# A change to a kernel

A Trainium2 kernel in raw Bass. Each change is traced through the code before it is run; then its result is given, and at the end why.

## The reference

~~~python
import numpy as np
import jax
import jax.numpy as jnp
def _softmax(x, axis=-1):
    return jax.nn.softmax(x, axis=axis)
def _gelu(x):
    return jax.nn.gelu(x, approximate=True)
def _silu(x):
    return jax.nn.silu(x)
def _sigmoid(x):
    return jax.nn.sigmoid(x)
def _layernorm(x, axis=-1, eps=1e-5):
    m = jnp.mean(x, axis=axis, keepdims=True)
    v = jnp.var(x, axis=axis, keepdims=True)
    return (x - m) / jnp.sqrt(v + eps)
def _scatter_add(tgt, idx, src, axis=0):
    return tgt.at[idx].add(src)
def _segment_sum(src, seg, n):
    return jax.ops.segment_sum(src, seg, n)
kernel_name = 'mk_adj_resnorm_d2_adj_128_08a8eb'
def setup_inputs(seed: int = 0):
    np.random.seed(seed)
    _w = jnp.asarray
    def _rec_inputs():
        import jax
        import jax.numpy as jnp
        _gk = jax.random.key(seed)
        x = -0.000929 + 1 * jax.random.normal(jax.random.fold_in(_gk, 1), (2708, 128), jnp.float32)
        _w = (1.0 + jnp.arange(2708, dtype=jnp.float32)) ** -0.5
        _w = _w / _w.mean()
        _pij = jnp.clip(0.00590842 * _w[:, None] * _w[None, :], 0.0, 1.0)
        _a = jax.random.uniform(jax.random.fold_in(_gk, 2), (2708, 2708)) < _pij
        _af = _a.astype(jnp.float32)
        adj = _af
        return x, adj
    x, adj = _rec_inputs()
    def _L0_gnn_setup():
        import jax, jax.numpy as jnp
        import numpy as np
        N, D = (8192, 128)
        EDGE_PROB = 0.005
        COS_EPS = 1e-08
        key = jax.random.key(seed)
        kx, ka = jax.random.split(key)
        x = jax.random.normal(kx, (N, D), dtype=jnp.float32)
        adj = (jax.random.uniform(ka, (N, N)) < EDGE_PROB).astype(jnp.float32)
        return {'t': jnp.float32(0.0), 'x': x, 'adj': adj, 'alpha': jnp.float32(0.5), 'beta': jnp.float32(1.0)}
    _L0_gnn_all = _L0_gnn_setup()
    _L0_gnn_in = {k: v for k, v in _L0_gnn_all.items() if k in ('t', 'alpha', 'beta', )}
    del _L0_gnn_all
    def _L1_gnn_setup():
        import jax, jax.numpy as jnp
        import numpy as np
        N_NODE = 4096
        N_FEA_IN = 128
        N_FEA_OUT = 128
        key = jax.random.key(seed)
        k_x, k_a, k_w, k_att = jax.random.split(key, 4)
        stdv_w = 1.0 / np.sqrt(N_FEA_OUT)
        stdv_a = 1.0 / np.sqrt(2 * N_FEA_OUT)
        X = jax.random.normal(k_x, (N_NODE, N_FEA_IN), dtype=jnp.float32)
        A = jax.random.uniform(k_a, (N_NODE, N_NODE), dtype=jnp.float32)
        W = jax.random.uniform(k_w, (N_FEA_IN, N_FEA_OUT), minval=-stdv_w, maxval=stdv_w, dtype=jnp.float32)
        a = jax.random.uniform(k_att, (1, 2 * N_FEA_OUT), minval=-stdv_a, maxval=stdv_a, dtype=jnp.float32)
        return {'X': X, 'A': A, 'W': W, 'a': a}
    _L1_gnn_all = _L1_gnn_setup()
    _L1_gnn_in = {k: v for k, v in _L1_gnn_all.items() if k in ('W', 'a', )}
    del _L1_gnn_all
    return {
        "x": x,
        "adj": adj,
        "L0_gnn_t": _L0_gnn_in["t"],
        "L0_gnn_alpha": _L0_gnn_in["alpha"],
        "L0_gnn_beta": _L0_gnn_in["beta"],
        "L1_gnn_W": _L1_gnn_in["W"],
        "L1_gnn_a": _L1_gnn_in["a"],
    }
def reference(x, adj, L0_gnn_t, L0_gnn_alpha, L0_gnn_beta, L1_gnn_W, L1_gnn_a):
    import jax
    import jax.numpy as jnp
    def _L0_gnn_ref(t, x, adj, alpha, beta):
        import jax, jax.numpy as jnp
        import numpy as np
        N, D = (8192, 128)
        EDGE_PROB = 0.005
        COS_EPS = 1e-08
        deg = jnp.clip(adj.sum(axis=1), 1.0)
        dis = deg ** (-0.5)
        adj_norm = dis[:, None] * adj * dis[None, :]
        diffusion = adj_norm @ x - x
        norms = jnp.maximum(jnp.linalg.norm(x, axis=-1), COS_EPS)
        sim = x @ x.T / (norms[:, None] * norms[None, :])
        attn = jax.nn.softmax(beta * sim * adj, axis=1)
        attn = jax.lax.stop_gradient(attn)
        return diffusion + jax.nn.sigmoid(alpha) * (attn @ x - x)
    def _L1_gnn_ref(X, A, W, a):
        import jax, jax.numpy as jnp
        import numpy as np
        N_NODE = 4096
        N_FEA_IN = 128
        N_FEA_OUT = 128
        XW = jnp.matmul(X, W)
        f = W.shape[1]
        s_col = jnp.matmul(XW, a[0, :f])
        s_row = jnp.matmul(XW, a[0, f:])
        Z1 = jax.nn.leaky_relu(s_row[:, None] + s_col[None, :], negative_slope=0.01)
        den = jnp.exp(Z1)
        num = jnp.matmul(A, den)
        att = jnp.where(num != 0, den / jnp.where(num != 0, num, 1.0), 0.0)
        H = jnp.matmul(A, jnp.matmul(att, XW))
        return H
    x = _layernorm(x + _L0_gnn_ref(L0_gnn_t, x, adj, L0_gnn_alpha, L0_gnn_beta), axis=-1)
    x = _layernorm(x + _L1_gnn_ref(x, adj, L1_gnn_W, L1_gnn_a), axis=-1)
    return x
_drawn_inputs = setup_inputs
def setup_inputs(seed=0):
    import zlib
    import numpy as np
    out = dict(_drawn_inputs(seed))
    spreads = {}
    factors = {}
    for name, (base, spread) in spreads.items():
        noise = np.random.default_rng([zlib.crc32(name.encode()), seed]).standard_normal(out[name].shape)
        drawn = base * np.exp(spread * noise) if base else spread * noise
        out[name] = jnp.asarray(drawn.astype(out[name].dtype))
    for name, factor in factors.items():
        out[name] = (out[name] * factor).astype(out[name].dtype)
    return out
~~~

## The kernel

This version passes the check below. Parts that the changes do not touch are left out, as marked.

~~~python
from contextlib import ExitStack
import concourse.bass as bass
from concourse import mybir
P = 128
N = 2708
T = 22
NP = T * P
D = 128
LAST = N - (T - 1) * P
CH = [(c * 452, min(452, N - c * 452)) for c in range(6)]
NC = len(CH)
GRP = [(g * 4, min(4, T - g * 4)) for g in range(6)]
PAIR = [(2 * g, 2) for g in range(T // 2)]
SL = [(0, 6), (6, 6), (12, 6), (18, 4)]
UNITS = [(jt, c) for jt in range(T) for c in range(NC)]
NU = len(UNITS)
XS = 1024.0
# ... lines 18 to 20 left out
EARLY = 11
# ... lines 22 to 30 left out
BETA_PLAIN = 16.0
LN_EPS = 1e-5
COS_EPS = 1e-8
ALU = mybir.AluOpType
ACT = mybir.ActivationFunctionType
AX = mybir.AxisListType
# ... lines 37 to 42 left out
class Waiting:
# ... lines 44 to 46 left out
    def wait_ge(self, sem, value):
        if value > self.met.get(id(sem), 0):
            self.met[id(sem)] = value
            self.eng.wait_ge(sem, value)
# ... lines 51 to 54 left out
class Chain:
    def __init__(self, sem):
        self.sem = sem
        self.n = 0
    def step(self, ins):
        self.n += 1
        ins.then_inc(self.sem, 1)
        return self.n
def rows_of(t):
    return P if t < T - 1 else LAST
def adj_resnorm2_kernel(nc, x, adjT, alpha, beta, W, a, rowk, out):
    with ExitStack() as ctx:
        def sb(name, shape, dt=F32):
            return ctx.enter_context(nc.sbuf_tensor(name, shape, dt))
        def sem(name):
            return ctx.enter_context(nc.semaphore(name))
# ... lines 71 to 75 left out
        X = sb("X", [P, NP])
        AO = sb("AO", [P, NP])
        XN = sb("XN", [P, NP])
# ... lines 79 to 83 left out
        flag = sb("flag", [1, 1], I32)
# ... lines 85 to 99 left out
        hc = RF[:, 0:2 * D].rearrange("p (q d) -> p q d", q=2)
# ... lines 101 to 105 left out
        racc = [RF[:, 1920 + 2 * T * q:1920 + 2 * T * (q + 1)].rearrange("p (q t) -> p q t", q=2) for q in range(2)]
        wk = RF[:, 2008:2008 + 6 * T].rearrange("p (q t) -> p q t", q=6)
        parts = RF[:, 2140:2140 + 3 * T // 2].bitcast(BF16).rearrange("p (q t) -> p q t", q=3)
# ... lines 109 to 115 stand in the diff
        ES = R1[:, 2 * NP:3 * NP]
        Elow = [R1[:, 3 * NP + q * RW // 2:3 * NP + (q + 1) * RW // 2].bitcast(BF16) for q in range(3)]
        xnh = XN[:, 0:NP // 2].bitcast(FP16)
        xnl = XN[:, NP // 2:NP].bitcast(FP16)
        xp = R1[:, 3 * NP:4 * NP].bitcast(FP16).rearrange("p (t c d) -> p t c d", t=T, c=2)
        xd3 = R1[:, 0:NP].rearrange("p (t d) -> p t d", t=T)
        XWs = X3
        rcb = R1[:, 0:2 * NP].rearrange("p (q n) -> p q n", q=2)
        rb = R1[:, 0:NP]
# ... lines 125 to 160 left out
        XWh = X[:, :].bitcast(BF16).rearrange("p (t d c) -> p t d c", t=T, c=2)
        YT = R1[:, 0:NP]
        xpY = R1[:, 2 * NP:3 * NP].bitcast(FP16).rearrange("p (t c d) -> p t c d", t=T, c=2)
        bcol, sig, eal = sm[:, 0:1], sm[:, 1:2], sm[:, 2:3]
        braw, araw = sm[:, 4:5], sm[:, 5:6]
        half, mhalf = sm[:, 7:8], sm[:, 8:9]
# ... lines 167 to 169 left out
        pm, top = sm[:, 16:17], sm[0:1, 17:18]
        up_x, down_x, up_y, down_y = (sm[:, q:q + 1] for q in range(18, 22))
        sq, nrm, rn, deg, dis, rs, rrs, scol, srow, cs, rsrt, wu, wl = (st[:, i, :] for i in range(13))
        onesf, rs4, selr = (ring[:, q, 0:P] for q in range(3))
        onesb = RF[:, 2180:2180 + P // 2].bitcast(BF16)
        baseN, pcol = nrm, sm[:, 12:13]
        c99, r01, isempty = rs, rrs, FR[:, 4216:4216 + T]
        stf, idxf = st[:, :, :].rearrange("p q t -> p (q t)"), idx[:, :, :].rearrange("p q t -> p (q t)")
        orow = ring[0:1, 5, 0:P]
# ... lines 179 to 194 stand in the diff
            sem(n) for n in ("s_logit", "s_z", "s_exp", "s_low", "s_esum", "s_gather", "s_deg", "s_degmax",
                             "s_aotA", "s_aotD"))
        s_maxl, s_maxz, s_maxT, s_maxo, s_zraw = (sem(n) for n in ("s_maxl", "s_maxz", "s_maxT", "s_maxo", "s_zraw"))
        s_pad, s_xp, s_rs, s_rsum, s_aoT, s_ao = (sem(n) for n in ("s_pad", "s_xp", "s_rs", "s_rsum", "s_aoT", "s_ao"))
        s_spread, s_tail, s_rstd, s_x1 = sem("s_spread"), sem("s_tail"), sem("s_rstd"), sem("s_x1")
        s_xs, s_wT, s_wE = sem("s_xs"), sem("s_wT"), sem("s_wE")
        s_x1T, s_x1Tc, s_rc, s_rcE, s_xw, s_xwc = (
            sem(n) for n in ("s_x1T", "s_x1Tc", "s_rc", "s_rcE", "s_xw", "s_xwc"))
        s_gset, s_rkset, s_ext, s_tie, s_less, s_diag, s_rowsum, s_rkmm, s_idx3, s_idxc = (
            sem(n) for n in ("s_gset", "s_rkset", "s_ext", "s_tie", "s_less", "s_diag", "s_rowsum", "s_rkmm",
                             "s_idx3", "s_idxc"))
        s_vals, s_ohl, s_perm = ([sem(f"{n}{k}") for k in "rc"] for n in ("s_vals", "s_ohl", "s_perm"))
        s_refmm, s_refs, s_wexp, s_w3, s_blocks = (
            sem(n) for n in ("s_refmm", "s_refs", "s_wexp", "s_w3", "s_blocks"))
        s_cdiag, s_cball, s_cbc, s_mask, s_win, s_winmm, s_zt, s_eexp, s_mkb, s_ehi, s_E, s_tabh, s_tab = (
            sem(n) for n in ("s_cdiag", "s_cball", "s_cbc", "s_mask", "s_win", "s_winmm", "s_zt", "s_eexp", "s_mkb",
                             "s_ehi", "s_E", "s_tabh", "s_tab"))
        s_denz, s_dene, s_denb = sem("s_denz"), sem("s_dene"), sem("s_denb")
        s_num, s_ln, s_z1, s_sub, s_att1, s_alo, s_y, s_xws = (
            sem(n) for n in ("s_num", "s_ln", "s_z1", "s_sub", "s_att1", "s_alo", "s_y", "s_xws"))
        s_empty, s_emptymm, s_rbm, s_erb, s_c99, s_ends = (
            sem(n) for n in ("s_empty", "s_emptymm", "s_rbm", "s_erb", "s_c99", "s_ends"))
        s_YTd, s_YTT, s_yhi, s_ylo, s_ysum = (sem(n) for n in ("s_YTd", "s_YTT", "s_yhi", "s_ylo", "s_ysum"))
        s_sumA, s_sumD, s_sel = (sem(n) for n in ("s_sumA", "s_sumD", "s_sel"))
        s_H, s_tail1, s_rstd1, s_fin = sem("s_H"), sem("s_tail1"), sem("s_rstd1"), sem("s_fin")
# ... lines 220 to 224 left out
        V, S, G, TE = nc.vector, nc.scalar, nc.gpsimd, nc.tensor
        CONST, ID_OK, PC_OK = 13, 2, 4
        SMALL = [(Wt[:, :], W), (ac, a), (kc[:, :], rowk),
                 (braw, beta.broadcast_to([P, 1])), (araw, alpha.broadcast_to([P, 1]))]
        W_IN = 16 * len(SMALL)
# ... lines 230 to 252 left out
        def moments(it):
            at = 12 + 3 * (it % 4)
            return ln[0:rows_of(it), at:at + 1], ln[0:rows_of(it), at + 1:at + 2], ln[0:rows_of(it), at + 2:at + 3]
# ... lines 256 to 262 left out
        block = ctx.enter_context(nc.Block())
        @block.sync
# ... lines 265 to 273 stand in the diff
                q(ATd[h * 11 * P:(h + 1) * 11 * P, :].rearrange("(t p) n -> p t n", p=P),
                  AT2[:, h * 11:(h + 1) * 11, 0:N // 2]).then_inc(s_ATd, 16)
            for g, (t0, nb) in enumerate(PAIR):
# ... lines 277 to 286 left out
        def _(eng):
            gp = Waiting(eng)
            def load_AT(t):
                G.dma_start(AT[:, t, 0:N], adjT[t * P:(t + 1) * P, :]).then_inc(s_AT[t], 16)
            G.memset(ident[:, :], 0.0).then_inc(s_const, 1)
            gp.wait_ge(s_const, 1)
            G.affine_select(out=ident[:, :], in_=ident[:, :], compare_op=ALU.not_equal, fill=1.0,
                            base=0, pattern=[[-1, P]], channel_multiplier=1).then_inc(s_const, 1)
            G.memset(half, 0.5).then_inc(s_const, 1)
            G.memset(mhalf, -0.5).then_inc(s_const, 1)
            G.memset(tiny, TINY).then_inc(s_const, 1)
            G.memset(ones[:, :], 1.0).then_inc(s_const, 1)
            G.memset(onec, 1.0).then_inc(s_const, 1)
            G.memset(U[:, :], 1.0).then_inc(s_const, 1)
            G.iota(idx[:, 0, :].bitcast(I32), pattern=[[P, T]], base=0, channel_multiplier=1).then_inc(s_const, 1)
            gp.wait_ge(s_const, 9)
            G.affine_select(out=U[:, :], in_=U[:, :], compare_op=ALU.is_gt, fill=0.0,
                            base=0, pattern=[[-1, P]], channel_multiplier=1).then_inc(s_const, 1)
            G.iota(idx[:, 3, :].bitcast(I32), pattern=[[P, T]], base=0, channel_multiplier=0).then_inc(s_const, 1)
# ... lines 306 to 323 stand in the diff
                        load_AT(t)
                    G.memset(R1[:, NP:NP + P], 1.0).then_inc(s_maxo, 1)
                for u, (jt, c) in enumerate(UNITS):
                    rows, (c0, w) = rows_of(jt), CH[c]
                    z, ES_ = ring[0:rows, u % 6, 0:w], ES[0:rows, c0:c0 + w]
                    if c == 0 and jt == T - 1:
                        gp.wait_ge(s_degmax, 1)
                        G.tensor_tensor(dis, dis, mhalf.broadcast_to([P, T]), ALU.pow)
# ... lines 332 to 334 left out
                    else:
                        i = G.tensor_tensor(ES_, ES_, z, ALU.add)
                    i.then_inc(s_esum, 1)
                    if not shifted and u % 6 == 5 and EARLY + u // 6 < T:
                        load_AT(EARLY + u // 6)
            gp.wait_ge(s_flag, 1)
            beta_large = eng.value_load(flag[0:1, 0:1], min_val=0, max_val=1)
# ... lines 342 to 351 left out
            G.memset(AOT[:, N:NP], 0.0).then_inc(s_pad, 1)
            for it in range(T):
# ... lines 354 to 356 left out
                G.tensor_scalar(rstd, var, LN_EPS, None, ALU.add).then_inc(s_rstd, 1)
                gp.wait_ge(s_rstd, 2 * it + 1)
                G.tensor_tensor(rstd, rstd, mhalf[0:m, :], ALU.pow).then_inc(s_rstd, 1)
# ... lines 360 to 364 left out
                G.tensor_scalar(AO3[0:m, it, :], hc[0:m, s, :], mean, rstd, ALU.subtract, ALU.mult).then_inc(s_x1, 1)
# ... lines 366 to 375 left out
            gp.wait_ge(s_w, W_IN)
            for q, col in enumerate((n_below, n_above)):
                G.tensor_copy(counts[:, q, :], col.broadcast_to([P, P])).then_inc(s_gset, 1)
            for q, row in enumerate((P - 1, LAST - 1)):
                G.tensor_copy(lasts[:, q, :], ident[:, row:row + 1].broadcast_to([P, P])).then_inc(s_gset, 1)
# ... lines 381 to 393 left out
            def split_xw(t):
# ... lines 395 to 401 left out
                G.tensor_tensor(XWh[:, t, :, 0], XWs[:, t, :], iota[:, :], ALU.subtract).then_inc(s_xws, 1)
# ... lines 403 to 419 left out
            G.memset(YT[:, N:NP], 0.0).then_inc(s_pad, 1)
            for it in range(T):
# ... lines 422 to 425 left out
                G.tensor_scalar(rstd, var, LN_EPS, None, ALU.add).then_inc(s_rstd1, 1)
                gp.wait_ge(s_rstd1, 2 * it + 1)
                G.tensor_tensor(rstd, rstd, mhalf[0:m, :], ALU.pow).then_inc(s_rstd1, 1)
                gp.wait_ge(s_rstd1, 2 * it + 2)
                G.tensor_scalar(h, h, mean, rstd, ALU.subtract, ALU.mult).then_inc(s_fin, 1)
        @block.scalar
        def _(eng):
# ... lines 433 to 447 stand in the diff
                    z, _ = exps(u, rows)
                    av.wait_ge(s_z, u + 1)
                    if shifted:
                        S.activation(z, z, ACT.Exp).then_inc(s_exp, 1)
                    else:
# ... lines 453 to 458 stand in the diff
            av.wait_ge(s_flag, 1)
            beta_large = eng.value_load(flag[0:1, 0:1], min_val=0, max_val=1)
# ... lines 461 to 466 left out
            av.only(met)
            av.wait_ge(s_wT, 1)
# ... lines 469 to 475 stand in the diff
                S.activation(Wrep[:, q * P:(q + 1) * P], PSALL[:, 4, 256 + 1 - q:256 + 2 - q].broadcast_to([P, P]),
                             ACT.Copy).then_inc(s_wE, 1)
            av.wait_ge(s_empty, 1)
            for t in range(T):
                S.activation(emptied[:, t * P:(t + 1) * P], ident[:, :], ACT.Copy, scale=isempty[:, t:t + 1]).then_inc(s_wE, 1)
            def xw_part(part, g):
                t0, nb = PAIR[g]
                w, h = nb * P, g % 2
                if part == "rows":
# ... lines 485 to 487 left out
                    S.activation(x1T[h][:, 0:w], PSALL[:, 4, 0:w], ACT.Copy).then_inc(s_x1Tc, 1)
                else:
# ... lines 490 to 492 left out
                    S.activation(rcb[:, :, t0 * P:t0 * P + w], PSALL[:, 7, :].rearrange("p (q n) -> p q n", q=2),
                                 ACT.Copy).then_inc(s_rcE, 1)
# ... lines 495 to 497 left out
                    S.activation(XWb[h], PSALL[:, 4, 256:256 + w], ACT.Copy).then_inc(s_xwc, 1)
# ... lines 499 to 523 left out
            S.activation(wu, wu, ACT.Exp).then_inc(s_wexp, 1)
            S.activation(wl, wl, ACT.Exp, scale=SLOPE).then_inc(s_wexp, 1)
# ... lines 526 to 528 left out
            def table_factor(g):
# ... lines 530 to 532 left out
                for t in range(t0, t0 + nb):
                    S.activation(zt3[:, t, :], zt3[:, t, :], ACT.Exp, bias=mkb[:, t:t + 1]).then_inc(s_eexp, 1)
# ... lines 535 to 553 left out
            for h in range(2):
                av.wait_ge(s_eexp, 11 * (h + 1))
                S.activation(Ehi[:, h * 11 * P:(h + 1) * 11 * P], zt[:, h * 11 * P:(h + 1) * 11 * P], ACT.Copy).then_inc(s_ehi, 1)
            den_exp(0, 1)
            def sums_out(c):
# ... lines 559 to 561 left out
                S.activation(sums[:, c0:c0 + w], PSALL[0:84, c, 0:w], ACT.Copy).then_inc(s_sumA, 1)
            def table_high(c):
                c0, w = CH[c]
                av.wait_ge(s_sel, c + 1)
                S.activation(tab[:, c0:c0 + w], PSALL[:, c, 0:w], ACT.Copy).then_inc(s_tabh, 1)
# ... lines 567 to 572 left out
            def attention_scores(v):
# ... lines 574 to 580 left out
                S.activation(z_of(v), rb[:, c0:c0 + w], ACT.Relu, bias=c99[:, v // 3:v // 3 + 1]).then_inc(s_z1, 1)
            attention_scores(0)
            def attention_exp(v):
                av.wait_ge(s_sub, v + 1)
                S.activation(z_of(v), z_of(v), ACT.Exp).then_inc(s_att1, 1)
            for v in range(NV):
# ... lines 587 to 592 left out
                av.wait_ge(s_const, CONST)
                S.activation(tL.rearrange("p (q w) -> p q w", q=2), PSALL[:, 6:8, 0:RW], ACT.Ln, bias=tiny).then_inc(s_ln, 1)
# ... lines 595 to 602 left out
                if v == 6:
                    S.activation(erb, rb[:, 0:N], ACT.Exp, scale=SLOPE / (1.0 - SLOPE)).then_inc(s_erb, 1)
            attention_exp(NV - 1)
            for p in range(3):
                c0, w = wide_of(p)
                av.wait_ge(s_YTd, 2 * (p + 1))
                S.activation(magn[p][:, 0:w], YT[:, c0:c0 + w], ACT.Abs, accum_out=ysum[:, p:p + 1]).then_inc(s_ysum, 1)
            av.wait_ge(s_up, 2)
            for g, (t0, nb) in enumerate(GRP):
                av.wait_ge(s_YTT, g + 1)
                S.activation(xpY[:, t0:t0 + nb, 0, :], PSALL[:, g, 0:nb * P].rearrange("p (b d) -> p b d", b=nb),
                             ACT.Identity, scale=up_y).then_inc(s_yhi, 1)
        @block.vector
# ... lines 616 to 637 stand in the diff
                sl = slice(t0 * P, (t0 + nb) * P)
                dv.wait_ge(s_xnh, g + 1)
                V.tensor_tensor(xnl[:, sl], PSALL[:, g % 2, 0:nb * P], xnh[:, sl], ALU.subtract).then_inc(s_xnl, 1)
# ... lines 641 to 665 stand in the diff
                    z, M = ring[0:rows, u % 6, 0:w], Mb[0:rows, c0:c0 + w]
                    dv.wait_ge(s_maxl, u + 1)
                    dv.wait_ge(s_AT[jt], 16)
                    dv.wait_ge(s_bcol, 1)
                    if u:
                        dv.wait_ge(s_maxz, 2 * u)
                    V.scalar_tensor_tensor(z, PSALL[0:rows, 6 + u % 2, 0:w], bcol[0:rows, :],
# ... lines 673 to 678 left out
                dg = R1[:, NP + P:NP + 2 * P]
                for t in range(T):
# ... lines 681 to 683 left out
                    V.tensor_reduce(eal[0:cols, :], PSALL[0:cols, 6, 0:P], AX.X, ALU.max).then_inc(s_maxz, 1)
                    dv.wait_ge(s_maxz, 2 * NU + 3 * t + 1)
                    V.tensor_scalar(dg[0:cols, :], ident[0:cols, :], eal[0:cols, :], None, ALU.mult).then_inc(s_maxz, 1)
# ... lines 687 to 689 left out
            def attention(shifted):
# ... lines 691 to 693 left out
                for u in range(NU + 4):
                    if u < NU:
# ... lines 696 to 700 left out
                        dv.wait_ge(s_bcol, 1)
# ... lines 702 to 704 left out
                        if c == 0:
                            dv.wait_ge(s_deg, 2 * jt + 1)
                            for e1, t0, t1 in ((P, 0, T - 1), (LAST, T - 1, T)):
                                V.tensor_tensor(deg[0:e1, t0:t1], deg[0:e1, t0:t1], PSALL[0:e1, b, DEG + t0:DEG + t1],
                                                ALU.add).then_inc(s_deg, 1)
# ... lines 710 to 712 left out
                        if shifted:
                            V.scalar_tensor_tensor(z, PSALL[0:rows, b, 0:w], bcol[0:rows, :], A_,
                                                   ALU.mult, ALU.mult).then_inc(s_zraw, 1)
                            dv.wait_ge(s_zraw, u + 1)
# ... lines 717 to 722 stand in the diff
                        z, upper = exps(q, rows)
                        dv.wait_ge(s_exp, q + 1)
                        V.tensor_tensor(exp_low(q, rows), z, upper, ALU.subtract).then_inc(s_low, 1)
# ... lines 726 to 729 left out
            dv.wait_ge(s_flag, 1)
            beta_large = eng.value_load(flag[0:1, 0:1], min_val=0, max_val=1)
# ... lines 732 to 734 left out
            dv.only(met)
            with eng.Else():
# ... lines 737 to 742 stand in the diff
                V.scalar_tensor_tensor(dst[:, :, 1, :], src, up, dst[:, :, 0, :], ALU.mult, ALU.subtract).then_inc(s_xp, 1)
            dv.wait_ge(s_aotA, 3)
# ... lines 745 to 748 left out
            for g, (t0, nt) in enumerate(SL):
                V.tensor_tensor(xd3[:, t0:t0 + nt, :], X3[:, t0:t0 + nt, :],
                                dis[:, t0:t0 + nt].unsqueeze(2).broadcast_to([P, nt, D]), ALU.mult).then_inc(s_xp, 1)
                dv.wait_ge(s_xp, 3 * g + 1)
                split2(xd3[:, t0:t0 + nt, :], xp[:, t0:t0 + nt], up_x, 3 * g + 2)
            V.tensor_scalar(isempty, deg, 0.0, EMPTY, ALU.is_equal, ALU.mult).then_inc(s_empty, 1)
            down_ok = own.step(V.tensor_scalar(rn, dis, down_x, None, ALU.mult))
            k = own.step(V.memset(rs, 1.0))
            dv.wait_ge(s_rsum, 1)
            dv.wait_ge(s_dve2, k)
# ... lines 759 to 761 left out
            k = own.step(V.reciprocal(rrs, rs))
            dv.wait_ge(s_dve2, k)
            rs_ok = own.step(V.tensor_scalar(rrs, rrs, sig, None, ALU.mult))
            dv.wait_ge(s_const, CONST)
            k = own.step(V.tensor_copy(base, idx[:, 3, :]))
            own.step(V.tensor_copy(pcol, idx[:, 0, 0:1]))
            dv.wait_ge(s_dve2, k)
            k = own.step(V.tensor_scalar(baseN, base, -1.0, float(N - P), ALU.mult, ALU.add))
            dv.wait_ge(s_dve2, k)
            k = own.step(V.tensor_copy(baseN[:, T - 1:T], idx[:, 0, T - 1:T]))
            dv.wait_ge(s_dve2, k)
# ... lines 773 to 775 left out
            def norm_in(h, it, sem_, base_):
                m, s = rows_of(it), 6 * (it % 2)
                at = 12 + 3 * (it % 4)
                V.bn_stats(ln[0:m, s:s + 6], h).then_inc(sem_, 1)
                dv.wait_ge(sem_, base_ + 1)
                V.bn_aggr(ln[0:m, at:at + 2], ln[0:m, s:s + 6]).then_inc(sem_, 1)
            def attention_rows(g):
# ... lines 783 to 785 left out
                dv.wait_ge(s_dve2, rs_ok)
                V.tensor_tensor(sl, PSALL[:, 6 + g % 2, 0:nb * P].rearrange("p (b d) -> p b d", b=nb),
                                rrs[:, t0:t0 + nb].unsqueeze(2).broadcast_to([P, nb, D]), ALU.mult).then_inc(s_ao, 1)
                dv.wait_ge(s_ao, 2 * g + 1)
                dv.wait_ge(s_xs, 4)
                V.tensor_tensor(sl, sl, X3[:, t0:t0 + nb, :], ALU.subtract).then_inc(s_ao, 1)
            def rank_steps(steps):
                for kind, t in steps:
                    n, rows, lo = STEP[kind, t], rows_of(t), t * P
                    dv.wait_ge(s_rcE, t // 2 + 1)
                    dv.wait_ge(s_const, CONST)
# ... lines 797 to 1030 left out
            def den_all(jt):
                met = dv.covered()
                with eng.If(where["wide"] == 1):
# ... lines 1034 to 1039 left out
                    V.tensor_tensor(den_f3, den_f3, r01n.unsqueeze(2).broadcast_to([P, T, P]), ALU.max).then_inc(s_denz, 2)
                    dv.wait_ge(s_dene, jt + 1)
                    V.tensor_tensor(den_h[:, 0:T, :, 0], den_f3, den_h[:, 0:T, :, 1], ALU.subtract).then_inc(s_denb, 1)
# ... lines 1043 to 1046 left out
            for h in range(2):
                dv.wait_ge(s_ehi, h + 1)
                V.scalar_tensor_tensor(EX[:, h * 11 * P:(h + 1) * 11 * P], Ehi[:, h * 11 * P:(h + 1) * 11 * P], e_part,
                                       zt[:, h * 11 * P:(h + 1) * 11 * P], ALU.mult, ALU.add).then_inc(s_E, 1)
# ... lines 1051 to 1056 left out
            def table(c):
                c0, w = CH[c]
                dv.wait_ge(s_tabh, c + 1)
                V.scalar_tensor_tensor(tab[:, c0:c0 + w], tab[:, c0:c0 + w], tab_part, PSALL[:, c, 0:w],
                                       ALU.mult, ALU.add).then_inc(s_tab, 1)
# ... lines 1062 to 1067 left out
            def attention_low(v):
                high, lower = halves_of(v)
                dv.wait_ge(s_att1, v + 1)
                V.tensor_tensor(lower, z_of(v), high, ALU.subtract).then_inc(s_alo, 1)
            for v in range(NV):
# ... lines 1073 to 1075 left out
                V.tensor_tensor(z_of(v), z_of(v), tL[:, 0:wide_of(v)[1]], ALU.subtract).then_inc(s_sub, 1)
# ... lines 1077 to 1096 left out
                        c0, w = CH[c]
                        V.tensor_tensor(YT[:, c0:c0 + w], PSALL[:, c, 0:w], erb[:, c0:c0 + w], ALU.mult).then_inc(s_YTd, 1)
            V.memset(orow, 1.0)
# ... lines 1100 to 1106 stand in the diff
                V.scalar_tensor_tensor(xpY[:, t0:t0 + nb, 1, :], PSALL[:, g, 0:nb * P].rearrange("p (b d) -> p b d", b=nb), up_y,
                                       xpY[:, t0:t0 + nb, 0, :], ALU.mult, ALU.subtract).then_inc(s_ylo, 1)
            for it in range(T):
                m = rows_of(it)
                h = hb[0:m, it % HB, :]
                ps = PSALL[0:m, out_bank[it], 0:2 * D]
# ... lines 1113 to 1115 left out
                V.scalar_tensor_tensor(h, ps[:, 0:D], down_y[0:m, :], AO3[0:m, it, :], ALU.mult, ALU.add).then_inc(s_tail1, 1)
                dv.wait_ge(s_tail1, TAIL * it + 1)
                V.scalar_tensor_tensor(h, ps[:, D:2 * D], down_y[0:m, :], h, ALU.mult, ALU.add).then_inc(s_tail1, 1)
                dv.wait_ge(s_tail1, TAIL * it + 2)
                if it >= 4:
                    dv.wait_ge(s_fin, it - 3)
                norm_in(h, it, s_tail1, TAIL * it + 2)
# ... lines 1123 to 1132 stand in the diff
            pe.wait_ge(s_const, CONST)
            for g, (t0, nb) in enumerate(GRP):
                pe.wait_ge(s_xn, g + 1)
                if g >= 2:
                    pe.wait_ge(s_xnl, g - 1)
# ... lines 1138 to 1144 stand in the diff
                for k, (lh, rh) in enumerate(((xnh, xnh), (xnh, xnl), (xnl, xnh))):
                    m = TE.matmul(PSALL[0:rows, b, 0:w], lh[:, jt * P:jt * P + rows], rh[:, c0:c0 + w],
                                  start=(k == 0), stop=(k == 2))
                return m
            def maxima():
                for u, (jt, c) in enumerate(UNITS):
# ... lines 1151 to 1154 left out
                for t in range(T):
                    cols = rows_of(t)
                    dg = R1[:, NP + P:NP + 2 * P]
# ... lines 1158 to 1160 left out
                    TE.matmul(PSALL[:, 7, 0:cols], R1[0:cols, NP:NP + P], dg[0:cols, 0:cols],
                              start=True, stop=True).then_inc(s_maxT, 1)
                pe.wait_ge(s_maxz, 2 * NU + 3 * T)
            def attention(shifted):
                if shifted:
                    maxima()
                for u in range(NU + 4):
# ... lines 1168 to 1181 left out
                    if u >= 4:
# ... lines 1183 to 1186 left out
                        pe.wait_ge(s_up, 1)
                        if whole(q):
                            pe.wait_ge(s_exp, q + 1)
# ... lines 1190 to 1199 stand in the diff
                        m.then_inc(s_gather, 1)
            pe.wait_ge(s_flag, 1)
            beta_large = eng.value_load(flag[0:1, 0:1], min_val=0, max_val=1)
# ... lines 1203 to 1209 left out
            def spread_group(it, k):
                t0, nt = SL[k]
                pe.wait_ge(s_xp, 3 * (k + 1))
                for jt in range(t0, t0 + nt):
                    ins = TE.matmul(PSALL[:, it % 4, 0:2 * D], AT[:, jt, it * P:(it + 1) * P], xp[:, jt, :, :].rearrange("p c d -> p (c d)"),
                                    start=(jt == 0), stop=(jt == T - 1))
                return ins
            def spread(it):
                for k in range(len(SL)):
# ... lines 1219 to 1414 left out
            for v in range(NV + LAG):
                if v < NV:
                    num(v)
                if v >= LAG:
# ... lines 1419 to 1422 left out
                    for q in range(2):
                        c = 2 * (p % 3) + q
                        part_of = slice(q * RW, q * RW + CH[c][1])
                        for k, (part, att) in enumerate(((1, high), (1, lower), (0, high))):
# ... lines 1427 to 1429 left out
            for g, (t0, nb) in enumerate(GRP):
                pe.wait_ge(s_YTd, min(NC, ((t0 + nb) * P - 1) // CH[0][1] + 1))
                if g == 5:
                    pe.wait_ge(s_pad, 2)
# ... lines 1434 to 1440 stand in the diff
            for g, (t0, nb) in enumerate(GRP):
                pe.wait_ge(s_ylo, g + 1)
# ... lines 1443 to 1453 left out
def kernel(x, adj, L0_gnn_t, L0_gnn_alpha, L0_gnn_beta, L1_gnn_W, L1_gnn_a):
    import numpy as np
# ... lines 1456 to 1458 left out
    x, adj = np.asarray(x), np.asarray(adj)
    xr = np.zeros((NP, D), x.dtype)
    xr[:N] = x
    at = np.zeros((NP, N), adj.dtype)
    at[:N] = adj.T
    kinds, copies = np.arange(P) % 42 < 21, np.arange(P) // 42
    used = copies < 3
    rowk = np.stack([used & kinds, used & ~kinds, -1.0 * (copies == 1), -1.0 * (copies == 2),
# ... lines 1467 to 1473 stand in the diff
    }
    args = [nc.dram_tensor(f"in_{k}", v.shape, mybir.dt.from_np(v.dtype), kind="ExternalInput").ap()
            for k, v in arrays.items()]
    args.append(nc.dram_tensor("out_0", (N, D), F32, kind="ExternalOutput").ap())
# ... lines 1478 to 1480 left out
~~~

## The check

Each version is built for the chip and then run in the instruction-level simulator with its race detector on. The run must end, and the outputs must be finite and agree with the reference within bounds. A version can fail by a data race, a semaphore race, a deadlock, NaN or inf, wrong values, a read of memory that it has not written, or a refusal by the build. The simulator fills memory that was never written with NaN and refuses most reads of bytes that still belong to an earlier tile.

## Change 1, to the kernel above

~~~diff
--- before.py
+++ after.py
@@ -109,7 +109,7 @@
         PSALL = ctx.enter_context(nc.psum_tensor("PSALL", [P, 8, 512], F32))
         X3 = X[:, :].rearrange("p (t d) -> p t d", t=T)
         AO3 = AO[:, :].rearrange("p (t d) -> p t d", t=T)
-        xh = AO[:, 0:NP // 2].bitcast(BF16).rearrange("p (t d) -> p t d", t=T)
+        xh = X[:, :].bitcast(BF16).rearrange("p (t d c) -> p t d c", t=T, c=2)[:, :, :, 1]
         xl = AO[:, NP // 2:NP].bitcast(BF16).rearrange("p (t d) -> p t d", t=T)
         Mb = R1[:, 0:NP]
         AOT = R1[:, NP:2 * NP]
@@ -179,16 +179,15 @@
         base = sq
         low = mk2[:, 0:T]
         xx = AO3
-        s_x, s_w = sem("s_x"), sem("s_w")
+        s_x, s_w = [sem(f"s_xin{k}") for k in range(len(SL))], sem("s_w")
         s_AT = [sem(f"s_AT{i}") for i in range(T)]
         s_ATd, s_iota = sem("s_ATd"), sem("s_iota")
         s_XWd = [sem(f"s_XWd{i}") for i in range(2)]
         s_AW, s_idxw = [sem(f"s_AW{i}") for i in range(3)], sem("s_idxw")
         s_out = [sem(f"s_out{i}") for i in range(HB)]
-        s_const, s_norm, s_xlrest = sem("s_const"), sem("s_norm"), sem("s_xlrest")
-        s_square, s_xnh, s_xh, s_ealpha = (sem(n) for n in ("s_square", "s_xnh", "s_xh", "s_ealpha"))
-        s_sq, s_xn, s_xnl, s_xlfirst, s_pm, s_flag = (
-            sem(n) for n in ("s_sq", "s_xn", "s_xnl", "s_xlfirst", "s_pm", "s_flag"))
+        s_const, s_norm, s_sig, s_xl = sem("s_const"), sem("s_norm"), sem("s_sig"), sem("s_xl")
+        s_square, s_xnh, s_ealpha = (sem(n) for n in ("s_square", "s_xnh", "s_ealpha"))
+        s_sq, s_xn, s_xnl, s_pm, s_flag = (sem(n) for n in ("s_sq", "s_xn", "s_xnl", "s_pm", "s_flag"))
         s_xnT, s_scale = sem("s_xnT"), sem("s_scale")
         s_dve, s_dve2, s_top, s_up, s_bcol = (sem(n) for n in ("s_dve", "s_dve2", "s_top", "s_up", "s_bcol"))
         s_logit, s_z, s_exp, s_low, s_esum, s_gather, s_deg, s_degmax, s_aotA, s_aotD = (
@@ -265,9 +264,8 @@
         def _(eng):
             sp = Waiting(eng)
             q = nc.sync.dma_start
-            q(X3, x.rearrange("(t p) d -> p t d", p=P)).then_inc(s_x, 16)
-            for dst, src in SMALL:
-                q(dst, src).then_inc(s_w, 16)
+            for k, (t0, nt) in enumerate(SL):
+                q(X[:, t0 * D:(t0 + nt) * D], x[:, t0 * D:(t0 + nt) * D]).then_inc(s_x[k], 16)
             for t in range(T):
                 sp.wait_ge(s_AT[t], 16)
             for h in range(2):
@@ -306,18 +304,15 @@
             gp.wait_ge(s_const, 11)
             G.memset(orow, 1.0).then_inc(s_const, 1)
             G.memset(ATpad, 0.0).then_inc(s_const, 1)
-            gp.wait_ge(s_const, CONST)
-            for t in range(4):
-                load_AT(t)
             G.iota(RF[:, 0:P].bitcast(I32), pattern=[[1, P]], base=0, channel_multiplier=0).then_inc(s_iota, 1)
             gp.wait_ge(s_iota, 1)
             G.tensor_copy(iota[:, :], RF[:, 0:P].bitcast(I32)).then_inc(s_iota, 1)
-            gp.wait_ge(s_sq, 2)
-            G.tensor_tensor(nrm, sq, half.broadcast_to([P, T]), ALU.pow).then_inc(s_norm, 1)
-            for t in range(4, EARLY):
+            gp.wait_ge(s_const, CONST)
+            for k, (t0, nt) in enumerate(SL):
+                gp.wait_ge(s_sq, k + 1)
+                G.tensor_tensor(nrm[:, t0:t0 + nt], sq[:, t0:t0 + nt], half.broadcast_to([P, nt]), ALU.pow).then_inc(s_norm, 1)
+            for t in range(EARLY):
                 load_AT(t)
-            gp.wait_ge(s_xh, 1)
-            G.tensor_tensor(xl[:, 4:T, :], X3[:, 4:T, :], xh[:, 4:T, :], ALU.subtract).then_inc(s_xlrest, 1)
             def attention(shifted):
                 if shifted:
                     for t in range(EARLY, T):
@@ -433,15 +428,14 @@
             eng.add_instruction(mybir.InstLoadActFuncSet(act_func_set_id=LN_EXP_SET, engine=mybir.EngineType.Activation,
                                                          name=nc.get_next_instruction_name()))
             av = Waiting(eng)
-            av.wait_ge(s_x, 16)
-            for t0, nt in ((0, 11), (11, 11)):
+            for dst, src in SMALL:
+                S.dma_start(dst, src).then_inc(s_w, 16)
+            for k, (t0, nt) in enumerate(SL):
+                av.wait_ge(s_x[k], 16)
                 S.activation(xx[:, t0:t0 + nt, :], X3[:, t0:t0 + nt, :], ACT.Square).then_inc(s_square, 1)
             for g, (t0, nb) in enumerate(GRP):
                 av.wait_ge(s_xnT, g + 1)
                 S.activation(xnh[:, t0 * P:(t0 + nb) * P], PSALL[:, g % 2, 0:nb * P], ACT.Copy).then_inc(s_xnh, 1)
-            S.activation(xh, X3, ACT.Copy).then_inc(s_xh, 1)
-            av.wait_ge(s_w, W_IN)
-            S.activation(eal, araw, ACT.Exp, scale=-1.0).then_inc(s_ealpha, 1)
             def attention(shifted):
                 for u, (jt, c) in enumerate(UNITS):
                     rows = rows_of(jt)
@@ -453,6 +447,8 @@
                         av.wait_ge(s_bcol, 1)
                         S.activation(z, z, ACT.Exp, scale=bcol[0:rows, :]).then_inc(s_exp, 1)
                 av.wait_ge(s_gather, NU)
+                av.wait_ge(s_w, W_IN)
+                S.activation(eal, araw, ACT.Exp, scale=-1.0).then_inc(s_ealpha, 1)
                 for c in range(0, NC, 2):
                     c0, w = CH[c]
                     S.activation(AOT[:, c0:c0 + w], PSALL[:, c, 0:w], ACT.Copy).then_inc(s_aotA, 1)
@@ -469,7 +465,7 @@
             S.activation(WTs, PSALL[:, 4, 0:P], ACT.Copy).then_inc(s_wE, 1)
             for k, (t0, nt) in enumerate(SL):
                 av.wait_ge(s_xp, 3 * k + 1)
-                av.wait_ge(s_bcol, 1)
+                av.wait_ge(s_sig, 1)
                 S.activation(X3[:, t0:t0 + nt, :], X3[:, t0:t0 + nt, :], ACT.Identity, scale=sig).then_inc(s_xs, 1)
             av.wait_ge(s_wT, 2)
             for q in range(2):
@@ -616,22 +612,24 @@
         def _(eng):
             dv = Waiting(eng)
             own = Chain(s_dve)
-            def scale_of(n, source, factor, up, down):
+            def scale_top(n, source):
                 dv.wait_ge(s_scale, 2 * n + 1)
-                k = own.step(V.tensor_reduce(top, source[0], AX.X, ALU.max))
+                k = own.step(V.tensor_reduce(top, source, AX.X, ALU.max))
                 dv.wait_ge(own.sem, k)
                 V.tensor_scalar(top, top, 1e-30, None, ALU.max).then_inc(s_top, 1)
+            def scale_set(n, source, factor, up, down):
                 dv.wait_ge(s_scale, 2 * n + 2)
-                k = own.step(V.tensor_scalar(down, source[1], factor * 2.0 ** -14, None, ALU.mult))
+                k = own.step(V.tensor_scalar(down, source, factor * 2.0 ** -14, None, ALU.mult))
                 dv.wait_ge(own.sem, k)
                 V.reciprocal(up, down).then_inc(s_up, 1)
-            for h, (t0, nt) in enumerate(((0, 11), (11, 11))):
-                dv.wait_ge(s_square, h + 1)
+            for k, (t0, nt) in enumerate(SL):
+                dv.wait_ge(s_square, k + 1)
                 V.tensor_reduce(sq[:, t0:t0 + nt], xx[:, t0:t0 + nt, :], AX.X, ALU.add).then_inc(s_sq, 1)
-            dv.wait_ge(s_norm, 1)
+            dv.wait_ge(s_norm, len(SL))
             k = own.step(V.tensor_scalar(nrm, nrm, COS_EPS, 1.0 / XS, ALU.max, ALU.mult))
             dv.wait_ge(s_dve, k)
             k = own.step(V.reciprocal(rn, nrm))
+            V.tensor_reduce(pm, nrm, AX.X, ALU.max).then_inc(s_pm, 1)
             dv.wait_ge(s_dve, k)
             def split_low(g):
                 t0, nb = GRP[g]
@@ -641,25 +639,25 @@
             for g, (t0, nb) in enumerate(GRP):
                 V.tensor_tensor(AO3[:, t0:t0 + nb, :], X3[:, t0:t0 + nb, :],
                                 rn[:, t0:t0 + nb].unsqueeze(2).broadcast_to([P, nb, D]), ALU.mult).then_inc(s_xn, 1)
-                if g:
+                if g == 0:
+                    dv.wait_ge(s_w, W_IN)
+                    k = own.step(V.tensor_tensor(eal[0:1, :], braw[0:1, :], braw[0:1, :], ALU.mult))
+                    V.tensor_scalar(bcol, braw, 1.0 / (XS * XS), None, ALU.mult).then_inc(s_bcol, 1)
+                    dv.wait_ge(s_dve, k)
+                    k = own.step(V.tensor_scalar(eal[0:1, :], eal[0:1, :], BETA_PLAIN ** 2, None, ALU.is_gt))
+                    dv.wait_ge(s_dve, k)
+                    V.tensor_copy(flag[:, :], eal[0:1, :]).then_inc(s_flag, 1)
+                else:
                     split_low(g - 1)
+                if g == 1:
+                    scale_top(0, PSALL[0:1, 5, 0:P])
+                if g == 3:
+                    scale_set(0, PSALL[:, 5, 0:1], XS, up_x, down_x)
             split_low(5)
-            dv.wait_ge(s_xh, 1)
-            V.tensor_tensor(xl[:, 0:4, :], X3[:, 0:4, :], xh[:, 0:4, :], ALU.subtract).then_inc(s_xlfirst, 1)
-            V.tensor_reduce(pm, nrm, AX.X, ALU.max).then_inc(s_pm, 1)
-            scale_of(0, (PSALL[0:1, 5, 0:P], PSALL[:, 5, 0:1]), XS, up_x, down_x)
-            dv.wait_ge(s_ealpha, 1)
-            k = own.step(V.tensor_scalar(eal, eal, 1.0, None, ALU.add))
-            dv.wait_ge(s_dve, k)
-            k = own.step(V.reciprocal(sig, eal))
-            dv.wait_ge(s_w, W_IN)
-            dv.wait_ge(s_dve, k)
-            V.tensor_scalar(bcol, braw, 1.0 / (XS * XS), None, ALU.mult).then_inc(s_bcol, 1)
-            k = own.step(V.tensor_tensor(eal[0:1, :], braw[0:1, :], braw[0:1, :], ALU.mult))
-            dv.wait_ge(s_dve, k)
-            k = own.step(V.tensor_scalar(eal[0:1, :], eal[0:1, :], BETA_PLAIN ** 2, None, ALU.is_gt))
-            dv.wait_ge(s_dve, k)
-            V.tensor_copy(flag[:, :], eal[0:1, :]).then_inc(s_flag, 1)
+            def x_lower(t):
+                V.tensor_tensor(xl[:, t, :], X3[:, t, :], xh[:, t, :], ALU.subtract).then_inc(s_xl, 1)
+            dv.wait_ge(s_xnT, len(GRP))
+            x_lower(0)
             def maxima():
                 for u, (jt, c) in enumerate(UNITS):
                     rows, (c0, w) = rows_of(jt), CH[c]
@@ -717,6 +715,8 @@
                             V.tensor_tensor(z, z, Mb[0:rows, c0:c0 + w], ALU.subtract).then_inc(s_z, 1)
                         else:
                             V.tensor_tensor(z, PSALL[0:rows, b, 0:w], A_, ALU.mult).then_inc(s_z, 1)
+                        if c == 3 and jt + 1 < T:
+                            x_lower(jt + 1)
                     q = u - 2
                     if 0 <= q < NU and not whole(q):
                         rows = rows_of(UNITS[q][0])
@@ -737,6 +737,11 @@
                 attention(True)
             dv.only(met)
             own = Chain(s_dve2)
+            dv.wait_ge(s_flag, 1)
+            dv.wait_ge(s_ealpha, 1)
+            k = own.step(V.tensor_scalar(eal, eal, 1.0, None, ALU.add))
+            dv.wait_ge(s_dve2, k)
+            V.reciprocal(sig, eal).then_inc(s_sig, 1)
             def split2(src, dst, up, step):
                 V.tensor_scalar(dst[:, :, 0, :], src, up, None, ALU.mult).then_inc(s_xp, 1)
                 dv.wait_ge(s_xp, step)
@@ -1100,7 +1105,8 @@
             dv.wait_ge(s_YTd, 6)
             dv.wait_ge(s_ysum, 3)
             V.scalar_tensor_tensor(pm, ysum[:, 0:1], ysum[:, 1:2], ysum[:, 2:3], ALU.add, ALU.add).then_inc(s_pm, 1)
-            scale_of(1, (PSALL[0:1, 6, 0:P], PSALL[:, 6, 0:1]), 1.0, up_y, down_y)
+            scale_top(1, PSALL[0:1, 6, 0:P])
+            scale_set(1, PSALL[:, 6, 0:1], 1.0, up_y, down_y)
             dv.wait_ge(s_up, 2)
             for g, (t0, nb) in enumerate(GRP):
                 dv.wait_ge(s_yhi, g + 1)
@@ -1123,10 +1129,11 @@
         @block.tensor
         def _(eng):
             pe = Waiting(eng)
-            def scale_of(n, bank):
+            def scale_row(n, bank):
                 pe.wait_ge(s_pm, n + 1)
                 pe.wait_ge(s_const, ID_OK)
                 TE.transpose(PSALL[0:1, bank, 0:P], pm, ident[:, :]).then_inc(s_scale, 1)
+            def scale_all(n, bank):
                 pe.wait_ge(s_top, n + 1)
                 pe.wait_ge(s_const, CONST)
                 TE.matmul(PSALL[:, bank, 0:1], orow, top, start=True, stop=True).then_inc(s_scale, 1)
@@ -1138,7 +1145,10 @@
                 for q in range(nb):
                     m = TE.transpose(PSALL[:, g % 2, q * P:(q + 1) * P], AO3[:, t0 + q, :], ident[:, :])
                 m.then_inc(s_xnT, 1)
-            scale_of(0, 5)
+                if g == 0:
+                    scale_row(0, 5)
+                if g == 2:
+                    scale_all(0, 5)
             def logits(jt, c, b):
                 rows, (c0, w) = rows_of(jt), CH[c]
                 pe.wait_ge(s_xnl, 6)
@@ -1190,10 +1200,7 @@
                             m = TE.matmul(PSALL[:, c, 0:w], X3[0:rows, jt, :], z, start=(jt == 0), stop=(jt == T - 1))
                         else:
                             pe.wait_ge(s_low, q // 2 + 1)
-                            if jt < 4:
-                                pe.wait_ge(s_xlfirst, 1)
-                            else:
-                                pe.wait_ge(s_xlrest, 1)
+                            pe.wait_ge(s_xl, jt + 1)
                             for k, (half_, e) in enumerate(((xh, upper), (xl, upper), (xh, exp_low(q, rows)))):
                                 m = TE.matmul(PSALL[:, c, 0:w], half_[0:rows, jt, :], e,
                                               start=(jt == 0 and k == 0), stop=(jt == T - 1 and k == 2))
@@ -1434,7 +1441,8 @@
                 for q in range(nb):
                     m = TE.transpose(PSALL[:, g, q * P:(q + 1) * P], YT[:, (t0 + q) * P:(t0 + q + 1) * P], ident[:, :])
                 m.then_inc(s_YTT, 1)
-            scale_of(1, 6)
+            scale_row(1, 6)
+            scale_all(1, 6)
             def output(it, jt):
                 return TE.matmul(PSALL[:, out_bank[it], 0:2 * D], AT[:, jt, it * P:(it + 1) * P], xpY[:, jt, :, :].rearrange("p c d -> p (c d)"),
                                  start=(jt == 0), stop=(jt == T - 1))
@@ -1467,7 +1475,7 @@
                      (copies == 0) & kinds, (copies == 0) & ~kinds, np.arange(P) % 42 % 21 + kinds,
                      2.0 ** 30 * (used & kinds), 2.0 ** 30 * (used & ~kinds)], axis=1).astype(np.float32)
     arrays = {
-        "x": xr, "adjT": at,
+        "x": np.ascontiguousarray(xr.reshape(T, P, D).transpose(1, 0, 2).reshape(P, T * D)), "adjT": at,
         "alpha": np.asarray(L0_gnn_alpha).reshape(1, 1), "beta": np.asarray(L0_gnn_beta).reshape(1, 1),
         "W": np.ascontiguousarray(L1_gnn_W), "a": np.ascontiguousarray(np.asarray(L1_gnn_a).reshape(2, D).T),
         "rowk": rowk,
~~~

### Trace

1. The diff in order.
- `xh` becomes the odd bf16 halves of `X`. `xl` stays in `AO` columns NP/2..NP.
- `s_x` becomes four semaphores. `s_sig` and `s_xl` are new; `s_xh`, `s_xlrest` and `s_xlfirst` go.
- SP loads `X` in four slices. The SMALL loads move to the scalar queue.
- GpSimd computes `nrm` in four parts, then loads AT 0..10. Its `xl` subtraction goes.
- ScalarE squares in four slices, drops the `xh` copy, and runs the alpha exp after the gather.
- VectorE splits `scale_of`, moves `pm` ahead of the GRP loop and `bcol`, `flag` and the scale into it, adds `x_lower`, and computes `sig` after attention.
- TensorE splits `scale_of` (banks 5 and 6) and waits on `s_xl`.
- The host lays `x` out as [P, T*D].

2. Layout of `X`. The host does `xr.reshape(T, P, D).transpose(1, 0, 2)`, so partition p, column t*128+d holds x[t*128+p, d]. The old load `"(t p) d -> p t d"` gave the same. Slices (0,6), (6,6), (12,6), (18,4) give columns 0..767, 768..1535, 1536..2303, 2304..2815, which is all 2816. Destination and source are both [128, nt*128] fp32. Each slice has its own semaphore and reaches 16 once. ScalarE waits `s_x[k]` before squaring slice k. VectorE reads all of `X3` only after `s_square` 4, so the loads are ordered before it.

3. Are the SMALL loads complete before use? There are five DMAs, each adding 16, and W_IN is 80. The printed waits on `s_w` ask for 80, so no partial total is trusted. ScalarE is an HWDGE issuer and the transfers are plain. VectorE now waits `s_w` at g == 0, and these DMAs are issued before ScalarE's first wait. That closes.

4. The norm chain. S writes `xx` slice k, V reduces it into `sq` (`s_sq` k+1), and G takes the power of `sq[:, t0:t0+nt]` into `nrm` (`s_norm`). G has waited for CONST = 13, which covers `half`. V waits `s_norm` 4, which implies all reductions have read `xx`, so later writes of `AO3` follow. V then scales `nrm`, waits on `s_dve`, starts the reciprocal, and reduces `nrm` into `pm`. The reduction only reads `nrm`, whose write has been waited for. The `s_dve` wait for `rn` still precedes the first multiply by `rn`.

5. Deadlock in the interleaved loop?
- PE g=0: needs `s_xn` 1, transposes to bank 0, then `scale_row(0, 5)` needs `s_pm` 1, already posted.
- V g=0: `s_xn` 1, then `s_w`, then `bcol` and `flag`. V g=1: `s_xn` 2, `split_low(0)` on `s_xnh` 1, then `scale_top` on `s_scale` 1, which PE posts after g=0.
- PE g=2: needs `s_xn` 3 and `s_xnl` 1. V g=2 issues `s_xn` 3 before its `split_low(1)`. Then `scale_all` needs `s_top` 1, posted in V g=1.
- V g=3: `s_xn` 4, `split_low(2)` needs the third transposes, then `scale_set` needs `s_scale` 2, which PE posts before it enters g=3. PE g=3 needs `s_xn` 4 and `s_xnl` 2, both before that point.
- g=5: PE needs `s_xnl` 4, issued by V in g=4. No cycle.

6. Bank 5. The GRP transposes use `g % 2`, banks 0 and 1. The write of row 0 (`s_scale` 1) precedes V's reduction. The matmul into `PSALL[:, 5, 0:1]` waits `s_top` 1, after that reduction. V's read of it waits `s_scale` 2. Could a gather matmul reach bank 5 too soon? `logits` waits `s_xnl` 6, and V waited on the `own` step reading bank 5 before that `split_low`. It closes.

7. `orow` is `ring[0:1, 5, 0:P]`, which attention reuses at u = 5. The matmul that reads it posts `s_scale` 2, V waits for that in `scale_set(0, ...)`, and V enters attention later. No overwrite before the read.

8. `eal` has several users. V writes `eal[0:1]` for the flag, each step waited on `s_dve`, and the copy to `flag` posts `s_flag`. S writes `eal` after its own `s_flag` wait and after `s_gather` NU. In the shifted path V's maxima also use `eal`, but S gets past the gather only after V's `s_z`, which V posts after maxima. `araw` is `sm[:, 5:6]`; the printed slices (0..2, 4, 7, 8, 12, 16..21) do not touch it. Lines 167 to 169 are not shown, so nothing is concluded from them.

9. `sig` now comes after attention. V waits `s_ealpha`, adds one with a wait on `s_dve2`, and posts `s_sig`. S's scaling of `X3` waits `s_sig` 1. S posts `s_ealpha` without needing anything V does afterwards, so no cycle. Does V read `sig` stale in `tensor_scalar(rrs, rrs, sig, ...)`? `dv.wait_ge(s_dve2, k)` stands before it for the reciprocal of `rs`, issued long after the one of `sig`. The Trainium skill's PSUM page gives VectorE a strict FIFO queue, and its VectorE page says a semaphore or an intervening op removes the stale read. The added `own` step shifts counts, but V's printed waits use returned values. Any wait on `s_dve2` by a constant would stand in lines not shown.

10. `xh` as a view. `X` bitcast to bf16 is [128, 5632], split t=22, d=128, c=2. Index c=1 is byte offset 2 of each word, the upper half of fp32 in little-endian order. As the stationary operand it is [rows, 128] with element step 2. The SBUF page of the Trainium skill requires only element alignment, so offset 2 is legal for bf16. The partition comes from dim 0. Both matmul operands are bf16.

11. Values. Truncation leaves less than 2^-7 of x, with the sign of x. `x_lower` stores x - xh in bf16, rounding by about 2^-9 of that, so near 2^-16 of x. The dropped product of `xl` and the low exp part is of order 2^-15. That is looser than rounding, but the residual is carried, so no truncation bias remains at first order, and layer normalisation follows on values of order one. Small against any reasonable bound.

12. `xl` overlay. `AO` columns 1408..2815 are AO3 blocks 11..21, read by transposes up to g=5. `dv.wait_ge(s_xnT, len(GRP))` precedes `x_lower(0)`. The other 21 calls come at c == 3 of jt = 0..20, so `s_xl` reaches 22. For jt=0 PE waits for 1; for jt=1, q=6, PE is at u=10 while `x_lower(1)` was issued at u=3; for jt=21, q=126, it was issued at u=123. Units later than the call are not needed by it, so no wait turns back. Each block is written once, so PE reading block jt is clear of V writing jt+1. The call runs in both branches, after the inner if.

13. `X` must survive until the last gather, since `xh` is now `X` itself. The printed S overwrite by `sig` comes after `s_gather` NU. The `xd3` products only read `X3`. The `XWh` and `XWs` writes are later.

14. The second scale. `scale_top(1, ...)` then `scale_set(1, ...)` match `scale_row(1, 6)` then `scale_all(1, 6)`, same order and counts 3, 2 and 4 as before. Semaphores grow by two net, and the printed names total near 160.

15. Weighing. No printed line gives a race, cycle or illegal operand. The riskiest new access is `xl` written over `AO3` blocks while transposes may still read them, closed by the wait on `s_xnT` 6. Next is the strided `xh` read, protected by `s_gather` NU before `X` is rescaled. The remaining doubt sits in unseen lines and in the slightly looser split. The forecast is a pass.

Verdict before the run: it passes the check (chance of passing: 85 in 100).

### Result

The version passed the check.

## Why change 1 passed

A near version produced NaN or inf:

~~~text
NonfiniteError: XN has 20584 nonfinite elements, 31.40869140625%
~~~

From that version to this one:

~~~diff
--- before.py
+++ after.py
@@ -186,5 +186,5 @@
         s_AW, s_idxw = [sem(f"s_AW{i}") for i in range(3)], sem("s_idxw")
         s_out = [sem(f"s_out{i}") for i in range(HB)]
-        s_const, s_sig, s_xl = sem("s_const"), sem("s_sig"), sem("s_xl")
+        s_const, s_norm, s_sig, s_xl = sem("s_const"), sem("s_norm"), sem("s_sig"), sem("s_xl")
         s_square, s_xnh, s_ealpha = (sem(n) for n in ("s_square", "s_xnh", "s_ealpha"))
         s_sq, s_xn, s_xnl, s_pm, s_flag = (sem(n) for n in ("s_sq", "s_xn", "s_xnl", "s_pm", "s_flag"))
@@ -305,12 +305,13 @@
             G.memset(orow, 1.0).then_inc(s_const, 1)
             G.memset(ATpad, 0.0).then_inc(s_const, 1)
-            gp.wait_ge(s_const, CONST)
-            for k in range(len(SL)):
-                gp.wait_ge(s_x[k], 16)
-            for t in range(EARLY):
-                load_AT(t)
             G.iota(RF[:, 0:P].bitcast(I32), pattern=[[1, P]], base=0, channel_multiplier=0).then_inc(s_iota, 1)
             gp.wait_ge(s_iota, 1)
             G.tensor_copy(iota[:, :], RF[:, 0:P].bitcast(I32)).then_inc(s_iota, 1)
+            gp.wait_ge(s_const, CONST)
+            for k, (t0, nt) in enumerate(SL):
+                gp.wait_ge(s_sq, k + 1)
+                G.tensor_tensor(nrm[:, t0:t0 + nt], sq[:, t0:t0 + nt], half.broadcast_to([P, nt]), ALU.pow).then_inc(s_norm, 1)
+            for t in range(EARLY):
+                load_AT(t)
             def attention(shifted):
                 if shifted:
@@ -625,8 +626,8 @@
                 dv.wait_ge(s_square, k + 1)
                 V.tensor_reduce(sq[:, t0:t0 + nt], xx[:, t0:t0 + nt, :], AX.X, ALU.add).then_inc(s_sq, 1)
-            dv.wait_ge(s_sq, len(SL))
-            k = own.step(V.tensor_scalar(nrm, sq, COS_EPS ** 2, 0.5, ALU.max, ALU.mult))
+            dv.wait_ge(s_norm, len(SL))
+            k = own.step(V.tensor_scalar(nrm, nrm, COS_EPS, 1.0 / XS, ALU.max, ALU.mult))
             dv.wait_ge(s_dve, k)
-            k = own.step(V.tensor_scalar(rn, nrm, -1.0, XS, ALU.mult, ALU.mult))
+            k = own.step(V.reciprocal(rn, nrm))
             V.tensor_reduce(pm, nrm, AX.X, ALU.max).then_inc(s_pm, 1)
             dv.wait_ge(s_dve, k)
@@ -652,5 +653,5 @@
                     scale_top(0, PSALL[0:1, 5, 0:P])
                 if g == 3:
-                    scale_set(0, PSALL[:, 5, 0:1], 1.0, up_x, down_x)
+                    scale_set(0, PSALL[:, 5, 0:1], XS, up_x, down_x)
             split_low(5)
             def x_lower(t):
~~~

The pass rests first on the normalisation values. GpSimd takes `ALU.pow` with `half` of `sq`. VectorE waits `dv.wait_ge(s_norm, len(SL))`, scales by `1.0 / XS`, and `V.reciprocal(rn, nrm)` gives 1024 over the norm. No normalised element exceeds about 1024, which fits the fp16 view `xnh`. A zero pad row keeps 0 times a finite `rn`.

The near version had no root and no reciprocal: `nrm` was 0.5 times `sq`, and `rn` was that times -1 and 1024. With `sq` near 128, `rn` is about -65536, so any |x| above roughly 1 leaves the fp16 range (maximum 65504) when `xnh` is written. The message fits: 20584 / 0.3140869 is 65536, which is 128 partitions by 512 fp16 elements, one GRP of four blocks, and about 31.7% of normal draws exceed 1 in size. That the first `xnh` write is the place is likely, since the message names only `XN`. The rule of range comes from the fp16 dtype in the code plus this arithmetic; the message gives the buffer and the count.

The overlay of `xl` on `AO3` holds through `dv.wait_ge(s_xnT, len(GRP))`, and `xh` holds because `X` is rescaled only after `s_gather` reaches NU.

On a chip. No chip run of this version is shown, and a pass in the simulator leaves that open.

The trace in hindsight. The forecast was right. Step 12 decided most of it, with step 13 for `xh` and step 5 for the split scale. Step 4 ordered the norm chain but never computed the size of `rn`, the quantity the near version broke. Recounts agree: 22 increments of `s_xl`, q = 126 against u = 123, a net growth of two semaphores. Step 14's total near 160 rests on the unprinted `HB`; the other printed names come to 151. Step 11's 2^-15 rests on `exps` and `exp_low`, which are left out, and step 8 left lines 167 to 169 open. The pass settles the accuracy for these inputs in the simulator; the shifted branch, with beta 1.0, was not run.

To carry over. When a change rewrites how a normalising factor is computed, evaluate it on a typical row and compare the product with the range of the narrowest dtype it is written to, besides checking its semaphores.
